# A change to a kernel

A Trainium2 kernel in Tile for eight cores. Each change is traced through the code before it is run; then its result is given, and at the end why.

## The inputs

From the reference program:

~~~python
kernel_name = 'mk_flamingo_gated_d1_seqx_r4_b3d528'
~~~

The reference program's inputs, by name, type and shape, before any split over the cores:

~~~text
x: bfloat16 [4, 512, 256]
ctx_1024: bfloat16 [4, 512, 256]
g_xattn: bfloat16 [1]
g_ffn: bfloat16 [1]
L0_xattn_W_kv: bfloat16 [256, 512]
L0_xattn_W_q: bfloat16 [256, 256]
L0_xattn_W_proj: bfloat16 [256, 256]
L0_xattn_b_proj: bfloat16 [256]
L0_ffn_gate_w: bfloat16 [8, 256]
L0_ffn_w_up: bfloat16 [8, 768, 256]
L0_ffn_w_down: bfloat16 [8, 256, 384]
L0_ffn_sg_gate: bfloat16 [384, 256]
L0_ffn_sg_up: bfloat16 [384, 256]
L0_ffn_sg_down: bfloat16 [256, 384]
~~~

## The kernel

This version passes the check below.

~~~python
import concourse.bass as bass
from concourse import bass_isa, mybir
from concourse.masks import make_identity
BF = mybir.dt.bfloat16
F32 = mybir.dt.float32
ALU = mybir.AluOpType
ACT = mybir.ActivationFunctionType
EPS = 1e-5
SUM_LO = 1e-25
SUM_HI = 1e30
CORES = ("core_a", "core_b", "hbm")
def input_shard_spec():
    return {
        "x": (("core_a", "core_b"), "hbm", None),
        "ctx_1024": (("core_a", "core_b"), None, None),
        "L0_ffn_w_up": (CORES, None, None),
        "L0_ffn_w_down": (CORES, None, None),
    }
def kernel(tc, ins, outs):
    with (
        tc.sbuf_pool(name="const", bufs=1) as cp,
        tc.sbuf_pool(name="work", bufs=2) as wp,
        tc.psum_pool(name="ps_s", bufs=2) as ps_s,
        tc.psum_pool(name="ps_acc", bufs=2) as ps_acc,
        tc.psum_pool(name="ps_w", bufs=2) as ps_w,
        tc.manual_schedule(engines={mybir.EngineType.PE, mybir.EngineType.Activation, mybir.EngineType.DVE, mybir.EngineType.Pool}),
    ):
        body(tc, ins, outs, cp, wp, ps_s, ps_acc, ps_w)
def body(tc, ins, outs, cp, wp, ps_s, ps_acc, ps_w):
    nc = tc.nc
    V, G, A, T, S = nc.vector, nc.gpsimd, nc.scalar, nc.tensor, nc.sync
    out = outs[0]
    n = 128
    def load(eng, shape, src, name):
        t = cp.tile(shape, BF, name=name)
        eng.dma_start(out=t[:], in_=src)
        return t
    x_src = ins["x"][0].rearrange("(t p) d -> p t d", p=128)
    ctx_src = ins["ctx_1024"][0].rearrange("(t p) d -> p t d", p=128)
    kv_src = ins["L0_xattn_W_kv"][:].rearrange("(t p) d -> p t d", p=128)
    x_sb = cp.tile([128, 2, 256], BF, name="x_sb")
    ctx_sb = cp.tile([128, 4, 256], BF, name="ctx_sb")
    wkv = cp.tile([128, 2, 512], BF, name="wkv")
    S.dma_start(out=x_sb[:, 0], in_=x_src[:, 0])
    A.dma_start(out=ctx_sb[:, 0:2], in_=ctx_src[:, 0:2])
    S.dma_start(out=wkv[:, :, 0:256], in_=kv_src[:, :, 0:256])
    A.dma_start(out=ctx_sb[:, 2:4], in_=ctx_src[:, 2:4])
    wq = load(S, [128, 2, 256], ins["L0_xattn_W_q"][:].rearrange("(t p) d -> p t d", p=128), "wq")
    S.dma_start(out=wkv[:, :, 256:512], in_=kv_src[:, :, 256:512])
    S.dma_start(out=x_sb[:, 1], in_=x_src[:, 1])
    up_e = load(S, [128, 6, 256], ins["L0_ffn_w_up"][0].rearrange("(t p) d -> p t d", p=128), "up_e")
    dn_e = load(S, [128, 2, 384], ins["L0_ffn_w_down"][0].rearrange("(t p) f -> p t f", p=128), "dn_e")
    gate_s = load(S, [128, 3, 256], ins["L0_ffn_sg_gate"][:].rearrange("(t p) d -> p t d", p=128), "gate_s")
    up_s = load(S, [128, 3, 256], ins["L0_ffn_sg_up"][:].rearrange("(t p) d -> p t d", p=128), "up_s")
    dn_s = load(S, [128, 2, 384], ins["L0_ffn_sg_down"][:].rearrange("(t p) f -> p t f", p=128), "dn_s")
    wp_sb = load(S, [128, 2, 256], ins["L0_xattn_W_proj"][:].rearrange("(t p) d -> p t d", p=128), "wp_sb")
    bp = cp.tile([128, 256], BF, name="bp")
    G.memset(bp[:], 0.0)
    S.dma_start(out=bp[0:1], in_=ins["L0_xattn_b_proj"][:].unsqueeze(0))
    gw = cp.tile([128, 256], BF, name="gw")
    G.memset(gw[:], 0.0)
    S.dma_start(out=gw[0:8], in_=ins["L0_ffn_gate_w"][:])
    gg = cp.tile([128, 2], BF, name="gg")
    S.dma_start(out=gg[:, 0:1], in_=ins["g_xattn"][:].partition_broadcast(128))
    S.dma_start(out=gg[:, 1:2], in_=ins["g_ffn"][:].partition_broadcast(128))
    ident = cp.tile([128, 128], BF, name="ident")
    make_identity(nc, ident[:])
    nhalf = cp.tile([128, 2], F32, name="nhalf")
    G.memset(nhalf[:], -0.5)
    warm = cp.tile([128, 2], F32, name="warm")
    A.activation(out=warm[:], in_=nhalf[:], func=ACT.Exp)
    mask = cp.tile([128, 8], F32, name="mask")
    G.memset(mask[:], 1.0)
    G.affine_select(out=mask[:], in_=mask[:], compare_op=ALU.is_ge, fill=0.0, base=0, pattern=[[-16, 8]], channel_multiplier=1)
    G.affine_select(out=mask[:], in_=mask[:], compare_op=ALU.is_ge, fill=0.0, base=15, pattern=[[16, 8]], channel_multiplier=-1)
    maskb = cp.tile([128, 8], BF, name="maskb")
    G.tensor_copy(maskb[:], mask[:])
    zer = cp.tile([128, 512], BF, name="zer")
    V.memset(zer[:], 0.0)
    Vp = cp.tile([128, 4, 16, 32], BF, name="Vp")
    sf = cp.tile([128, 4, 512], F32, name="sf")
    pr = cp.tile([128, 4, 512], BF, name="pr")
    mx2 = cp.tile([128, 2, 512], F32, name="mx2")
    oT = cp.tile([128, 128], BF, name="oT")
    onesb = cp.tile([128, 128], BF, name="onesb")
    G.memset(onesb[:], 1.0)
    Va = cp.tile([128, 4, 16, 17], BF, name="Va")
    G.memset(Va[:, :, :, 16:17], 1.0)
    th = cp.tile([128, 2], F32, name="th")
    def rstd_of(mv, k):
        rs = wp.tile([128, 2], F32, name="rs")
        V.tensor_scalar(rs[:, 0:k], mv[:, 0:k, 1], EPS, None, ALU.add)
        G.tensor_tensor(rs[:, 0:k], rs[:, 0:k], nhalf[:, 0:k], ALU.pow)
        return rs
    xn = cp.tile([128, 2, 256], BF, name="xn")
    ln = {}
    def ln1a(t):
        st = wp.tile([128, 1, 6], F32, name="st")
        mv = wp.tile([128, 1, 2], F32, name="mv")
        V.bn_stats(st[:, 0], x_sb[:, t])
        V.bn_aggr(mv[:, 0], st[:, 0])
        ln[t] = mv, rstd_of(mv, 1)
    def ln1b(t):
        mv, rs1 = ln[t]
        V.tensor_scalar(xn[:, t], x_sb[:, t], mv[:, 0, 0:1], rs1[:, 0:1], ALU.subtract, ALU.mult)
    ctxT = cp.tile([128, 2, 512], BF, name="ctxT")
    def ctrans(kh):
        pt = ps_s.tile([128, 2, 2, 128], BF, name="pt", tag="s")
        for k in range(2):
            for c in range(2):
                T.transpose(pt[:, c, k], ctx_sb[:, 2 * kh + k, c * 128 : (c + 1) * 128], ident[:])
        A.copy(ctxT[:, :, kh * 256 : (kh + 1) * 256], pt[:].rearrange("p c k q -> p c (k q)"))
    xnT = cp.tile([128, 2, 256], BF, name="xnT")
    KT = cp.tile([128, 2, 512], BF, name="KT")
    QT = cp.tile([128, 2, 256], BF, name="QT")
    QTm = cp.tile([128, 2, 8, 256], BF, name="QTm")
    def kproj(g, lo, hi, eng):
        pk = ps_w.tile([128, 512], F32, name="pk", tag="w")
        for c in range(2):
            T.matmul(pk[:, lo:hi], lhsT=wkv[:, c, g * 128 : (g + 1) * 128], rhs=ctxT[:, c, lo:hi], start=c == 0, stop=c == 1)
        (A.copy if eng is A else V.tensor_copy)(KT[:, g, lo:hi], pk[:, lo:hi])
    def xtrans(t):
        pt = ps_w.tile([128, 2, 128], BF, name="pt", tag="w")
        for c in range(2):
            T.transpose(pt[:, c], xn[:, t, c * 128 : (c + 1) * 128], ident[:])
        V.tensor_copy(xnT[:, :, t * n : (t + 1) * n], pt[:])
    def qproj(g):
        pq = ps_acc.tile([128, n], F32, name="pq", tag="acc")
        for c in range(2):
            T.matmul(pq[:], lhsT=wq[:, c, g * 128 : (g + 1) * 128], rhs=xnT[:, c, 0:n], start=c == 0, stop=c == 1)
        return pq
    def qproj1():
        pq = ps_w.tile([128, 2, n], F32, name="pq1", tag="w")
        for g in range(2):
            for c in range(2):
                T.matmul(pq[:, g], lhsT=wq[:, c, g * 128 : (g + 1) * 128], rhs=xnT[:, c, n:], start=c == 0, stop=c == 1)
        V.tensor_copy(QT[:, :, n:], pq[:])
    def qmask(g, t, hq, eng, src=None):
        sl = slice(t * n, (t + 1) * n)
        src = QT[:, g, sl] if src is None else src[:]
        hs = slice(4 * hq, 4 * hq + 4)
        eng.tensor_tensor(QTm[:, g, hs, sl], src.unsqueeze(1).to_broadcast([128, 4, n]), maskb[:, hs].unsqueeze(2).to_broadcast([128, 4, n]), ALU.mult)
    def vproj(kk):
        pv = ps_w.tile([128, 2, 256], F32, name="pv", tag="w")
        for j in range(2):
            k = 2 * kk + j
            for c in range(2):
                T.matmul(pv[:, j], lhsT=ctxT[:, c, k * 128 : (k + 1) * 128], rhs=wkv[:, c, 256:512], start=c == 0, stop=c == 1)
        V.tensor_copy(Va[:, 2 * kk : 2 * kk + 2, :, 0:16], pv[:].rearrange("p j (h d) -> p j h d", d=16))
    pes = {}
    Os = [None, None]
    def sunit(ti, u, go=True):
        q, kh = divmod(u, 2)
        g, hq = divmod(q, 2)
        s = ps_s.tile([128, 2, 4, n], F32, name="s", tag="s")
        for j in range(2):
            k = 2 * kh + j
            T.matmul(s[:, j], lhsT=KT[:, g, k * 128 : (k + 1) * 128], rhs=QTm[:, g, 4 * hq : 4 * hq + 4, ti * n : (ti + 1) * n], start=True, stop=True)
        pes[ti, u] = s
        if go:
            eunit(ti, u)
    def eunit(ti, u):
        s = pes[ti, u]
        pe = wp.tile([128, 2, 4, n], BF, name="pe", bufs=8)
        A.activation(out=pe[:], in_=s[:], func=ACT.Exp, scale=0.25)
        pes[ti, u] = pe
    def pvunit(ti, q):
        if q == 0:
            Os[ti] = ps_acc.tile([128, 16, 17], F32, name="O", tag="acc")
        for hh in range(4):
            h = 4 * q + hh
            for k in range(4):
                T.matmul(Os[ti][:, h], lhsT=pes[ti, 2 * q + k // 2][:, k % 2, hh], rhs=Va[:, k, h], start=k == 0, stop=k == 3)
    mine = [cp.tile([128, 768], BF, name=f"mine{k}") for k in range(3)]
    wall = [cp.tile([128, 8, 768], BF, name=f"wall{k}") for k in range(3)]
    wsh = cp.tile([128, 3, 768], BF, name="wsh")
    ofin = [cp.tile([128, 256], BF, name=f"ofin{k}") for k in range(2)]
    oall = [cp.tile([128, 8, 256], BF, name=f"oall{k}") for k in range(2)]
    PIECES = [(0, 0, 128)] + [(1, lo, lo + 32) for lo in (0, 32, 64, 96)]
    gT = cp.tile([128, 2, 8], BF, name="gT")
    def wpiece(dst, gate, up, dn, ft, evac=True):
        pw = ps_w.tile([128, 6, 128], BF, name="pw", tag="w")
        for gu, src in ((0, gate), (1, up)):
            for c in range(2):
                T.transpose(pw[:, 2 * gu + c], src[:, ft, c * 128 : (c + 1) * 128], ident[:])
        for c in range(2):
            T.transpose(pw[:, 4 + c], dn[:, c, ft * 128 : (ft + 1) * 128], ident[:])
        if evac:
            V.tensor_copy(dst, pw[:].rearrange("p a b -> p (a b)"))
        return pw
    with tc.collective(
        replica_groups=[list(range(8))],
        shared_outs=[w[:] for w in wall] + [oall[k][lo:hi] for k, lo, hi in PIECES],
        sems=8,
    ) as cc:
        def own(ft):
            wpiece(mine[ft][:], up_e[:, 0:3], up_e[:, 3:6], dn_e, ft)
            inc = cc.remote_dma_broadcast_einops(wall[ft][:], mine[ft][:], remote_sem=cc.sems[ft], repeat="R p f -> S p R f")
            cc.wait_inc(cc.sems[ft], inc, acquire=[wall[ft][:]])
        def shared(ft, evac=True):
            return wpiece(wsh[:, ft], gate_s, up_s, dn_s, ft, evac)
        def shared_evac(ft, pw):
            V.tensor_copy(wsh[:, ft], pw[:].rearrange("p a b -> p (a b)"))
        def gates():
            pg = ps_w.tile([128, 2, 128], BF, name="pg", tag="w")
            for c in range(2):
                T.transpose(pg[:, c], gw[:, c * 128 : (c + 1) * 128], ident[:])
            V.tensor_copy(gT[:], pg[:, :, 0:8])
        x1s = [cp.tile([128, 256], F32, name=f"x1_{k}") for k in range(2)]
        xTs = [cp.tile([128, 2, n], BF, name=f"xT_{k}") for k in range(2)]
        xcs = [cp.tile([128, 8, 2, n], BF, name=f"xc_{k}") for k in range(2)]
        combs = [cp.tile([128, 8], BF, name=f"comb_{k}") for k in range(2)]
        tmp = {}
        def check(ti):
            sums = Os[ti][:, :, 16]
            cl = wp.tile([128, 16], F32, name="cl")
            V.tensor_scalar(cl[:], sums, SUM_LO, SUM_HI, ALU.max, ALU.min)
            bad = wp.tile([128, 16], BF, name="bad")
            V.tensor_tensor(bad[:], cl[:], sums, ALU.not_equal)
            tmp["bad", ti] = bad
        def flag(ti):
            pn = ps_w.tile([128, 16], F32, name="pn", tag="w")
            T.matmul(pn[:], lhsT=onesb[:], rhs=tmp["bad", ti][:], start=True, stop=True)
            fl = wp.tile([1, 1], mybir.dt.int32, name="fl")
            V.tensor_reduce(fl[:], pn[0:1, :], axis=mybir.AxisListType.X, op=ALU.max)
            tmp["fl", ti] = fl
        def guard(ti):
            reg = nc.values_load(tmp["fl", ti][0:1, 0:1], engines=[mybir.EngineType.PE, mybir.EngineType.Activation, mybir.EngineType.DVE, mybir.EngineType.Pool])
            with tc.If(reg != 0):
                exact(ti, tmp[ti])
        def exact(ti, On):
            V.memset(Vp[:], 0.0)
            V.tensor_copy(Vp[:, :, :, 0:17], Va[:])
            for q in range(4):
                g, hq = divmod(q, 2)
                for k in range(4):
                    ss = ps_w.tile([128, 512], F32, name="ss", tag="w")
                    T.matmul(ss[:], lhsT=KT[:, g, k * 128 : (k + 1) * 128], rhs=QTm[:, g, 4 * hq : 4 * hq + 4, ti * n : (ti + 1) * n], start=True, stop=True)
                    V.tensor_copy(sf[:, k], ss[:])
                V.tensor_tensor(mx2[:], sf[:, 0:2], sf[:, 2:4], ALU.max)
                V.tensor_tensor(mx2[:, 0], mx2[:, 0], mx2[:, 1], ALU.max)
                G.partition_all_reduce(mx2[:, 1], mx2[:, 0], 128, bass_isa.ReduceOp.max)
                V.tensor_tensor(sf[:], sf[:], mx2[:, 1].unsqueeze(1).to_broadcast([128, 4, 512]), ALU.subtract)
                A.activation(out=sf[:], in_=sf[:], func=ACT.Tanh, scale=0.125)
                V.tensor_scalar(sf[:], sf[:], -1.0, 1.0, ALU.mult, ALU.add)
                V.reciprocal(sf[:], sf[:])
                V.tensor_scalar(pr[:], sf[:], 2.0, -1.0, ALU.mult, ALU.add)
                po = ps_w.tile([128, 4, n], F32, name="po", tag="w")
                for k in range(4):
                    T.matmul(po[:], lhsT=Vp[:, k, 4 * q : 4 * q + 4], rhs=pr[:, k], start=k == 0, stop=k == 3)
                for h in range(4):
                    V.tensor_copy(oT[32 * h : 32 * h + 32], po[32 * h : 32 * h + 32, h])
                pt = ps_w.tile([128, 4, 32], BF, name="ptx", tag="w")
                T.transpose(pt[:].rearrange("p h d -> p (h d)"), oT[:], ident[:])
                rx = wp.tile([128, 4, 1], F32, name="rx")
                V.reciprocal(rx[:], pt[:, :, 16:17])
                V.tensor_tensor(On[:, q * 64 : (q + 1) * 64].rearrange("p (h d) -> p h d", d=16), pt[:, :, 0:16], rx[:].to_broadcast([n, 4, 16]), ALU.mult)
        def mid1r(ti):
            rec = wp.tile([128, 16, 1], F32, name="rec")
            V.reciprocal(rec[:], Os[ti][:, :, 16:17])
            tmp[ti] = rec
        def mid1(ti):
            O = Os[ti]
            rec = tmp[ti]
            On = wp.tile([128, 256], BF, name="On")
            V.tensor_tensor(On[:].rearrange("p (h d) -> p h d", d=16), O[:, :, 0:16], rec[:].to_broadcast([n, 16, 16]), ALU.mult)
            tmp[ti] = On
        def copyT(ti, dst, src):
            (V.tensor_copy if ti == 0 else A.copy)(dst, src)
        def mid1b(ti):
            pt = ps_w.tile([128, 2, 128], BF, name="pt2", tag="w")
            for c in range(2):
                T.transpose(pt[:, c], tmp[ti][:, c * 128 : (c + 1) * 128], ident[:])
            OnT = wp.tile([128, 2, n], BF, name="OnT")
            copyT(ti, OnT[:], pt[:])
            tmp[ti] = OnT
        def mid2(ti):
            pp = ps_w.tile([128, 256], F32, name="pp", tag="w")
            T.matmul(pp[:], lhsT=onesb[:], rhs=bp[:], start=True, stop=False)
            for c in range(2):
                T.matmul(pp[:], lhsT=tmp[ti][:, c], rhs=wp_sb[:, c], start=False, stop=c == 1)
            x1 = x1s[ti]
            V.scalar_tensor_tensor(x1[:], pp[:], th[:, 0:1], x_sb[:, ti], ALU.mult, ALU.add)
            st2 = wp.tile([128, 1, 6], F32, name="st2")
            mv2 = wp.tile([128, 1, 2], F32, name="mv2")
            V.bn_stats(st2[:, 0], x1[:])
            V.bn_aggr(mv2[:, 0], st2[:, 0])
            rs2 = rstd_of(mv2, 1)
            tmp[ti] = mv2, rs2
        def mid2b(ti):
            mv2, rs2 = tmp[ti]
            x1 = x1s[ti]
            xn2 = wp.tile([128, 256], BF, name="xn2")
            V.tensor_scalar(xn2[:], x1[:], mv2[:, 0, 0:1], rs2[:, 0:1], ALU.subtract, ALU.mult)
            tmp[ti] = xn2
        def mid3(ti):
            pt = ps_w.tile([128, 2, 128], BF, name="pt3", tag="w")
            for c in range(2):
                T.transpose(pt[:, c], tmp[ti][:, c * 128 : (c + 1) * 128], ident[:])
            V.tensor_copy(xTs[ti][:], pt[:])
        def mid4(ti):
            pl = ps_w.tile([128, 8], F32, name="pl", tag="w")
            for c in range(2):
                T.matmul(pl[:], lhsT=xTs[ti][:, c], rhs=gT[:, c], start=c == 0, stop=c == 1)
            m8 = wp.tile([128, 8], F32, name="m8")
            V.max(m8[:], pl[:])
            nb = wp.tile([128, 1], F32, name="nb")
            V.tensor_scalar(nb[:], m8[:, 0:1], m8[:, 1:2], -0.5, ALU.add, ALU.mult)
            sel = wp.tile([128, 8], F32, name="sel")
            V.tensor_scalar(sel[:], pl[:], m8[:, 1:2], 0.5, ALU.is_ge, ALU.mult)
            sg = wp.tile([128, 8], F32, name="sg")
            A.activation(out=sg[:], in_=pl[:], func=ACT.Tanh, bias=nb[:])
            tmp[ti] = sg, sel
        def mid4b(ti):
            sg, sel = tmp[ti]
            V.scalar_tensor_tensor(combs[ti][:], sg[:], 1.0, sel[:], ALU.add, ALU.mult)
        def mid5(ti, hf, mult=True):
            pc = ps_w.tile([128, 4, n], F32, name="pc", tag="w")
            for q in range(4):
                e = 4 * hf + q
                T.matmul(pc[:, q], lhsT=combs[ti][:, e : e + 1].to_broadcast([n, 128]), rhs=ident[:], start=True, stop=True)
            tmp["pc", ti, hf] = pc
            if not mult:
                return
            for k in range(2):
                mid5k(ti, hf, k)
        def mid5k(ti, hf, k):
            pc = tmp["pc", ti, hf]
            V.tensor_tensor(xcs[ti][:, 4 * hf : 4 * hf + 4, k], pc[:], xTs[ti][:, k].unsqueeze(1).to_broadcast([128, 4, n]), ALU.mult)
        order = [(8, f) for f in range(3)] + [(e, f) for lo in (0, 4) for f in range(3) for e in range(lo, lo + 4)]
        Ys = [None, None]
        hhs = {}
        done = [0, 0]
        def W(e, f):
            return wsh[:, f] if e == 8 else wall[f][:, e]
        def gu_mm(ti, us, big):
            ug = g_mm(ti, us, big)
            u_mm(ti, ug)
            return ug
        def g_mm(ti, us, big=True):
            m = 4 if big else 2
            gu = (ps_s if big else ps_w).tile([128, 2, m, n], F32, name="gu", tag="s" if big else "w")
            for ui, (e, f) in enumerate(us):
                w = W(e, f)
                for k in range(2):
                    T.matmul(gu[:, 0, ui], lhsT=w[:, k * 128 : (k + 1) * 128], rhs=xTs[ti][:, k], start=k == 0, stop=k == 1)
            return us, gu
        def u_mm(ti, ug):
            us, gu = ug
            for ui, (e, f) in enumerate(us):
                w = W(e, f)
                for k in range(2):
                    r = xTs[ti][:, k] if e == 8 else xcs[ti][:, e, k]
                    T.matmul(gu[:, 1, ui], lhsT=w[:, 256 + k * 128 : 256 + (k + 1) * 128], rhs=r, start=k == 0, stop=k == 1)
        def silu(ug):
            us, gu = ug
            nu = len(us)
            h1 = wp.tile([128, 4, n], F32, name="h1", bufs=3)
            A.activation(out=h1[:, :nu], in_=gu[:, 0, :nu], func=ACT.Silu)
            return us, gu, h1
        def mul(ug):
            us, gu, h1 = ug
            nu = len(us)
            hh = wp.tile([128, 4, n], BF, name="hh", bufs=4)
            V.tensor_tensor(hh[:, :nu], h1[:, :nu], gu[:, 1, :nu], ALU.mult)
            return us, hh
        def silu_t(ug):
            us, gu = ug
            nu = len(us)
            tt = wp.tile([128, 4, n], F32, name="tt")
            A.activation(out=tt[:, :nu], in_=gu[:, 0, :nu], func=ACT.Tanh, scale=0.5)
            return us, gu, tt
        def mul_t(ug):
            us, gu, tt = ug
            nu = len(us)
            hh = wp.tile([128, 4, n], BF, name="hh", bufs=4)
            h1 = wp.tile([128, 4, n], F32, name="h1", bufs=3)
            V.scalar_tensor_tensor(h1[:, :nu], tt[:, :nu], 1.0, gu[:, 0, :nu], ALU.add, ALU.mult)
            V.scalar_tensor_tensor(hh[:, :nu], h1[:, :nu], 0.5, gu[:, 1, :nu], ALU.mult, ALU.mult)
            return us, hh
        def y_unit(ti, uh):
            us, hh = uh
            if Ys[ti] is None:
                Ys[ti] = ps_acc.tile([128, 256], F32, name="Y", tag="acc")
            for ui, (e, f) in enumerate(us):
                T.matmul(Ys[ti][:], lhsT=hh[:, ui], rhs=W(e, f)[:, 512:768], start=done[ti] == 0, stop=done[ti] == 26)
                done[ti] += 1
        def fin(ti):
            V.scalar_tensor_tensor(ofin[ti][:], Ys[ti][:], th[:, 1:2], x1s[ti][:], ALU.mult, ALU.add)
            dst = out.rearrange("b (h t) d -> t (b h) d", h=2)
            for j, (k, lo, hi) in enumerate(PIECES):
                if k == ti:
                    inc = cc.remote_dma_broadcast_einops(oall[k][lo:hi], ofin[k][lo:hi], remote_sem=cc.sems[3 + j], repeat="R p f -> S p R f")
                    cc.wait_inc(cc.sems[3 + j], inc, acquire=[oall[k][lo:hi]])
                    S.dma_start(out=dst[k * n + lo : k * n + hi], in_=oall[k][lo:hi])
        def spin(k):
            dm = ps_acc.tile([128, 512], F32, name="dm", tag="acc")
            for _ in range(k):
                T.matmul(dm[:], lhsT=zer[:, 0:128], rhs=zer[:], start=True, stop=True)
        spin(6)
        ln1a(0)
        ln1b(0)
        ctrans(0)
        ctrans(1)
        xtrans(0)
        kproj(0, 0, 256, A)
        pq = qproj(0)
        kproj(0, 256, 512, A)
        qmask(0, 0, 0, V, pq)
        pq1 = qproj(1)
        V.tensor_copy(QT[:, 1, 0:n], pq1[:])
        sunit(0, 0)
        qmask(0, 0, 1, V, pq)
        sunit(0, 1)
        ln1a(1)
        kproj(1, 0, 512, V)
        ln1b(1)
        qmask(1, 0, 0, G)
        qmask(1, 0, 1, G)
        sunit(0, 2)
        vproj(0)
        sunit(0, 3)
        vproj(1)
        xtrans(1)
        sunit(0, 4)
        sunit(0, 5)
        own(0)
        pvunit(0, 0)
        qproj1()
        sunit(0, 6)
        for g in range(2):
            for hq in range(2):
                qmask(g, 1, hq, V if g + hq == 0 else G)
        pvunit(0, 1)
        own(1)
        sunit(0, 7)
        gates()
        own(2)
        sunit(1, 0)
        pvunit(0, 2)
        sunit(1, 1)
        pvunit(0, 3)
        check(0)
        mid1r(0)
        A.activation(out=th[:], in_=gg[:], func=ACT.Tanh)
        sunit(1, 2)
        flag(0)
        mid1(0)
        shared(0)
        guard(0)
        mid1b(0)
        sunit(1, 3)
        mid2(0)
        pvunit(1, 0)
        sunit(1, 4)
        shared(1)
        sunit(1, 5)
        pvunit(1, 1)
        sunit(1, 6)
        mid2b(0)
        mid3(0)
        p2 = shared(2, False)
        mid4(0)
        shared_evac(2, p2)
        sunit(1, 7)
        pvunit(1, 2)
        mid4b(0)
        mid5(0, 0)
        u0 = gu_mm(0, order[0:3], True)
        u0 = silu(u0)
        groups = [order[i : i + 4] for i in range(3, 27, 4)]
        prev = None
        for i, us in enumerate(groups):
            g = g_mm(0, us)
            if i == 0:
                pvunit(1, 3)
            u_mm(0, g)
            g = silu(g)
            if i == 0:
                y0u = mul(u0)
            if i == 1:
                y_unit(0, y0u)
                check(1)
                mid1r(1)
                flag(1)
                mid1(1)
            if i == 2:
                guard(1)
                mid1b(1)
            if i == 5:
                mid3(1)
            cur = mul(g)
            if i == 4:
                mid2b(1)
            if i == 3:
                mid2(1)
            if i == 1:
                mid5(0, 1)
            if i > 0:
                y_unit(0, prev)
            prev = cur
        groups = [order[0:3]] + [order[i : i + 4] for i in range(3, 23, 4)]
        mid4(1)
        a = silu(gu_mm(1, groups[0], True))
        mid4b(1)
        b = g_mm(1, groups[1])
        mid5(1, 0)
        y_unit(0, prev)
        u_mm(1, b)
        b = silu(b)
        a = mul(a)
        fin(0)
        b = mul(b)
        c = g_mm(1, groups[2])
        y_unit(1, a)
        u_mm(1, c)
        c = mul(silu(c))
        mid5(1, 1, False)
        mid5k(1, 1, 0)
        y_unit(1, b)
        d = gu_mm(1, groups[3], True)
        d = mul(silu(d))
        mid5k(1, 1, 1)
        y_unit(1, c)
        prev = d
        for us in groups[4:]:
            cur = mul(silu(gu_mm(1, us, True)))
            y_unit(1, prev)
            prev = cur
        e0 = mul(silu(gu_mm(1, order[23:25], False)))
        e1 = mul(silu(gu_mm(1, order[25:27], False)))
        y_unit(1, prev)
        y_unit(1, e0)
        y_unit(1, e1)
        fin(1)
~~~

## The check

Each version is built for the chip and then run in the instruction-level simulator with its race detector on. The run must end, and the outputs must be finite and agree with the reference within bounds. A version can fail by a data race, a semaphore race, a deadlock, NaN or inf, wrong values, a read of memory that it has not written, or a refusal by the build. The simulator fills memory that was never written with NaN and refuses most reads of bytes that still belong to an earlier tile. Tile gives a tile its slot at its first write; tiles of one tag take their slots in the order in which the code first writes them, while other ready work may be reordered; a deadlock over slots is found when the kernel is built.

## Change 1, to the kernel above

~~~diff
--- before.py
+++ after.py
@@ -229,14 +229,14 @@
             with tc.If(reg != 0):
                 exact(ti, tmp[ti])
         def exact(ti, On):
+            ps = ps_w.tile([128, 512], F32, name="ps", tag="w")
             V.memset(Vp[:], 0.0)
             V.tensor_copy(Vp[:, :, :, 0:17], Va[:])
             for q in range(4):
                 g, hq = divmod(q, 2)
                 for k in range(4):
-                    ss = ps_w.tile([128, 512], F32, name="ss", tag="w")
-                    T.matmul(ss[:], lhsT=KT[:, g, k * 128 : (k + 1) * 128], rhs=QTm[:, g, 4 * hq : 4 * hq + 4, ti * n : (ti + 1) * n], start=True, stop=True)
-                    V.tensor_copy(sf[:, k], ss[:])
+                    T.matmul(ps[:], lhsT=KT[:, g, k * 128 : (k + 1) * 128], rhs=QTm[:, g, 4 * hq : 4 * hq + 4, ti * n : (ti + 1) * n], start=True, stop=True)
+                    V.tensor_copy(sf[:, k], ps[:])
                 V.tensor_tensor(mx2[:], sf[:, 0:2], sf[:, 2:4], ALU.max)
                 V.tensor_tensor(mx2[:, 0], mx2[:, 0], mx2[:, 1], ALU.max)
                 G.partition_all_reduce(mx2[:, 1], mx2[:, 0], 128, bass_isa.ReduceOp.max)
@@ -245,13 +245,12 @@
                 V.tensor_scalar(sf[:], sf[:], -1.0, 1.0, ALU.mult, ALU.add)
                 V.reciprocal(sf[:], sf[:])
                 V.tensor_scalar(pr[:], sf[:], 2.0, -1.0, ALU.mult, ALU.add)
-                po = ps_w.tile([128, 4, n], F32, name="po", tag="w")
                 for k in range(4):
-                    T.matmul(po[:], lhsT=Vp[:, k, 4 * q : 4 * q + 4], rhs=pr[:, k], start=k == 0, stop=k == 3)
+                    T.matmul(ps[:], lhsT=Vp[:, k, 4 * q : 4 * q + 4], rhs=pr[:, k], start=k == 0, stop=k == 3)
                 for h in range(4):
-                    V.tensor_copy(oT[32 * h : 32 * h + 32], po[32 * h : 32 * h + 32, h])
-                pt = ps_w.tile([128, 4, 32], BF, name="ptx", tag="w")
-                T.transpose(pt[:].rearrange("p h d -> p (h d)"), oT[:], ident[:])
+                    V.tensor_copy(oT[32 * h : 32 * h + 32], ps[32 * h : 32 * h + 32, h * n : (h + 1) * n])
+                pt = ps[:, 0:128].rearrange("p (h d) -> p h d", d=32)
+                T.matmul(ps[:, 0:128], lhsT=oT[:], rhs=ident[:], start=True, stop=True)
                 rx = wp.tile([128, 4, 1], F32, name="rx")
                 V.reciprocal(rx[:], pt[:, :, 16:17])
                 V.tensor_tensor(On[:, q * 64 : (q + 1) * 64].rearrange("p (h d) -> p h d", d=16), pt[:, :, 0:16], rx[:].to_broadcast([n, 4, 16]), ALU.mult)
@@ -324,9 +323,14 @@
                 return
             for k in range(2):
                 mid5k(ti, hf, k)
-        def mid5k(ti, hf, k):
+        def mid5k(ti, hf, ep):
             pc = tmp["pc", ti, hf]
-            V.tensor_tensor(xcs[ti][:, 4 * hf : 4 * hf + 4, k], pc[:], xTs[ti][:, k].unsqueeze(1).to_broadcast([128, 4, n]), ALU.mult)
+            V.tensor_tensor(
+                xcs[ti][:, 4 * hf + 2 * ep : 4 * hf + 2 * ep + 2],
+                pc[:, 2 * ep : 2 * ep + 2].unsqueeze(2).to_broadcast([128, 2, 2, n]),
+                xTs[ti][:].unsqueeze(1).to_broadcast([128, 2, 2, n]),
+                ALU.mult,
+            )
         order = [(8, f) for f in range(3)] + [(e, f) for lo in (0, 4) for f in range(3) for e in range(lo, lo + 4)]
         Ys = [None, None]
         hhs = {}
@@ -446,9 +450,10 @@
         sunit(1, 2)
         flag(0)
         mid1(0)
-        shared(0)
+        p0 = shared(0, False)
         guard(0)
         mid1b(0)
+        shared_evac(0, p0)
         sunit(1, 3)
         mid2(0)
         pvunit(1, 0)
@@ -469,38 +474,42 @@
         u0 = gu_mm(0, order[0:3], True)
         u0 = silu(u0)
         groups = [order[i : i + 4] for i in range(3, 27, 4)]
-        prev = None
-        for i, us in enumerate(groups):
-            g = g_mm(0, us)
-            if i == 0:
-                pvunit(1, 3)
-            u_mm(0, g)
-            g = silu(g)
-            if i == 0:
-                y0u = mul(u0)
-            if i == 1:
-                y_unit(0, y0u)
-                check(1)
-                mid1r(1)
-                flag(1)
-                mid1(1)
-            if i == 2:
-                guard(1)
-                mid1b(1)
-            if i == 5:
-                mid3(1)
-            cur = mul(g)
-            if i == 4:
-                mid2b(1)
-            if i == 3:
-                mid2(1)
-            if i == 1:
-                mid5(0, 1)
-            if i > 0:
-                y_unit(0, prev)
-            prev = cur
+        g = g_mm(0, groups[0])
+        pvunit(1, 3)
+        u_mm(0, g)
+        g = silu(g)
+        u0 = mul(u0)
+        h0 = mul(g)
+        g1 = silu(gu_mm(0, groups[1], True))
+        y_unit(0, u0)
+        check(1)
+        mid1r(1)
+        flag(1)
+        mid1(1)
+        mid5(0, 1, False)
+        y_unit(0, h0)
+        g2 = silu(gu_mm(0, groups[2], True))
+        guard(1)
+        mid1b(1)
+        h1 = mul(g1)
+        mid5k(0, 1, 0)
+        mid5k(0, 1, 1)
+        y_unit(0, h1)
+        g3 = silu(gu_mm(0, groups[3], True))
+        h2 = mul(g2)
+        mid2(1)
+        y_unit(0, h2)
+        h3 = mul(g3)
+        g4 = silu(gu_mm(0, groups[4], True))
+        y_unit(0, h3)
+        h4 = mul(g4)
+        mid2b(1)
+        g5 = silu(gu_mm(0, groups[5], True))
+        mid3(1)
+        y_unit(0, h4)
+        mid4(1)
+        prev = mul(g5)
         groups = [order[0:3]] + [order[i : i + 4] for i in range(3, 23, 4)]
-        mid4(1)
         a = silu(gu_mm(1, groups[0], True))
         mid4b(1)
         b = g_mm(1, groups[1])
@@ -517,10 +526,10 @@
         c = mul(silu(c))
         mid5(1, 1, False)
         mid5k(1, 1, 0)
+        mid5k(1, 1, 1)
         y_unit(1, b)
         d = gu_mm(1, groups[3], True)
         d = mul(silu(d))
-        mid5k(1, 1, 1)
         y_unit(1, c)
         prev = d
         for us in groups[4:]:
~~~

### Trace

1. The hunks, in order.
 - `exact`: one F32 tile `ps` [128,512], tag "w", replaces `ss`, `po` and `ptx`. The BF transpose becomes a matmul into `ps[:, 0:128]`.
 - `mid5k`: third argument becomes `ep`. It writes `xcs[ti][:, 4*hf+2*ep : +2]` for both k, from `pc` (PSUM) and `xTs`.
 - `shared(0)` is split: `p0` (tag "w") is evacuated after `guard(0)` and `mid1b(0)`.
 - The ti=0 group loop is unrolled and reordered. `mid5(0,1,False)` leaves `pc` held across `guard(1)`, and `mid4(1)` moves before `mul(g5)`.
 - `mid5k(1,1,1)` moves ahead of `y_unit(1,b)`.

2. `exact`, bytes and flags. `ps` is 512 × 4 = 2048 bytes per partition, one bank, as `ss` was. Score matmuls use `start=True, stop=True`, so each overwrites all 512 columns. Then the four `pr` matmuls start at k=0 and stop at k=3, over the same columns. The PSUM page of the Trainium skill states that `first_mm` clears the whole bank's bits on the written quadrants and overwrites. Only one group is open at a time, so none loses a partial sum. The last matmul writes columns 0 to 127 and only those are read as `pt`.

3. `exact`, indices. `po[32h:32h+32, h]` had columns h·128 to h·128+127, which is `ps[..., h*n:(h+1)*n]`. For h=3 that is 384:512, in range. `lhsT=oT, rhs=ident` gives oT.T @ I, the transpose, now in F32. `pt` is [128,4,32]; column 16 is the sum, and 0:16 the values. Both operands are BF, the output F32 in PSUM: legal. Reads by V of `ps` before the next matmul overwrite are ordered by Tile's dependencies on the one tile. Values match the old form.

4. Do the "w" slots (two) suffice around `guard(0)`? Order of first writes: `pn` (flag 0), `p0`'s `pw`, `ps` inside the If, `pt2`, then `pp`.
 - `pn` is read by the `V.tensor_reduce` in `flag(0)`, before `guard(0)`; its slot is free for `ps`.
 - `p0` keeps the other slot. The old `exact` held `ss`/`po`/`ptx` in rotation, but the new one needs exactly one slot, so no step inside the If waits on `p0`.
 - `pt2` needs a slot while `p0` is held, and on V the `OnT` copy for ti=0 precedes `shared_evac(0, p0)`. Would `pt2` be tied to `p0`'s slot? The allocator takes slots from a free pool, and `ps` has its last access inside the If, so its slot is the one free. A strict rotation by count would instead deadlock here, but nothing printed describes slots that way.
 - `pp` in `mid2(0)` comes after `shared_evac(0, p0)` on V. No cycle.

5. Who reads `wsh[:, 0]` before its evacuation? The first reader is `gu_mm(0, order[0:3], True)`, long after. Closed.

6. "w" slots around `guard(1)`. First writes: `pn` (flag 1), `pc` from `mid5(0,1,False)`, `ps`, `pt2`, `pp`. `pn` is freed by the reduce in `flag(1)`. `pc` holds one slot, `ps` takes the other, then `pt2`. The `pt2` copy for ti=1 runs on A, and V next performs `h1 = mul(g1)` and both `mid5k(0,1,·)`, which need `g1`, `pc` and `xTs[0]`, all written earlier. So `pc` is released whichever slot `pt2` gets. `pp` follows both. No cycle.

7. New `mid5k` shapes. Output `xcs[:, 4hf+2ep : 4hf+2ep+2]` is [128,2,2,128]. `pc[:, 2ep:2ep+2]` is [128,2,128], unsqueezed at 2 to [128,2,1,128], broadcast to [128,2,2,128]; `xTs` [128,2,128] unsqueezed at 1. So element (e,k,t) = pc[e,t]·xT[k,t], as before. hf=1, ep=1 writes experts 6 and 7. Is the operand rank legal? `pc` has three free dims: steps 128, 0, 1. The skill's DVE scalar page gives `s3s3d3_tt` three 3-D patterns, and the SBUF page carries partitions separately in `num_active_channels`, so three free dims fit. Only one input is in PSUM.

8. Is every `xcs` element written before use? `mid5(0,0)` still loops 0,1 as ep, covering experts 0–3. `groups[0..2]` are experts 0–3. `groups[3]` is the first with 4–7, and `g3` comes after both `mid5k(0,1,·)`. For ti=1, `groups[3]` is `order[11:15]`, experts 0–3, f=2; `groups[4]` is `order[15:19]`, experts 4–7, after both `mid5k(1,1,·)`. Complete.

9. "s" slots (two) through the unrolled part. `u0` and `g` hold both. `g1` needs `u0`'s: `mul(u0)` precedes it. `g2` needs `g`'s: `h0` precedes. `g3` needs `g1`'s: `h1` precedes. `g4`: `h2`. `g5`: `h3`. Then `a` needs `g4`'s, with `h4` before, and `b` needs `g5`'s, with `prev = mul(g5)` before. No PE instruction waits on a V instruction placed behind it.

10. Accumulators. `acc`, after `dm` and the two `pq`: O0, O1, Y0, Y1. Y0's first write at `y_unit(0,u0)` needs O0, last read in `mid1(0)`. Y1 needs O1, last read in `mid1(1)`. Count for Y0: 3 + 5·4 (`h0`..`h4`) + 4 (`prev`) = 27, so `start` at done 0 and `stop` at done 26, and `y_unit(0, prev)` still precedes `fin(0)`. `hh` (bufs 4) and `h1` (bufs 3) have no more than about three live.

11. Chain for ti=1: `check`, `mid1r`, `flag`, `mid1`, `guard`, `mid1b`, `mid2`, `mid2b`, `mid3`, `mid4`, `mid4b`; `tmp[1]` is passed on in that order. V runs `mid2b(1)` before PE's `mid3` transposes, and `y_unit(0,h4)` needs `h4`, earlier on V. `mid4(1)`'s `pl` follows, then V's `max`, A's Tanh and `mul(g5)`. `xTs[1]` is written before `gu_mm(1, ...)`. The Python names `h1`, `g` in the body do not collide with the helpers' locals. Collective lines and semaphores are untouched.

12. Weighing. No fault was found in order, shape, values or space. The riskiest access is `pt2` in `mid1b(0)` while `p0` holds a "w" slot; it closes because `ps` is the only "w" tile in `exact` and its slot returns to the free pool. The second risk is the three-free-dim broadcast in `mid5k`, covered by the 3-D pattern. The version is expected to pass.

Verdict before the run: it passes the check (chance of passing: 86 in 100).

### Result

The version passed the check.

## Why change 1 passed

A near version deadlocked:

~~~text
concourse.bass_interp.DeadlockException: Deadlock detected!
Tile ss_470 (needed by I-467, BassTileConditionalBlock from kernel.py::229) is waiting for a slot of tag 'w' of pool 'ps_w' (bufs=2); only 1 of that tag's slots is held (by pw_454), but this control-flow block can't start until as many are free as its body uses.
If the tiles on a line above must be live at the same time, raise bufs= for their tag or give some of them another tag.
Core 0, ins I-607, InstMatmult from kernel.py::273 deadlocked waiting for instruction I-503, InstTensorTensor from kernel.py::257 to complete in instruction I-607
[cut]
~~~

From that version to this one:

~~~diff
--- before.py
+++ after.py
@@ -230,4 +230,5 @@
                 exact(ti, tmp[ti])
         def exact(ti, On):
+            ps = ps_w.tile([128, 512], F32, name="ps", tag="w")
             V.memset(Vp[:], 0.0)
             V.tensor_copy(Vp[:, :, :, 0:17], Va[:])
@@ -235,7 +236,6 @@
                 g, hq = divmod(q, 2)
                 for k in range(4):
-                    ss = ps_w.tile([128, 512], F32, name="ss", tag="w")
-                    T.matmul(ss[:], lhsT=KT[:, g, k * 128 : (k + 1) * 128], rhs=QTm[:, g, 4 * hq : 4 * hq + 4, ti * n : (ti + 1) * n], start=True, stop=True)
-                    V.tensor_copy(sf[:, k], ss[:])
+                    T.matmul(ps[:], lhsT=KT[:, g, k * 128 : (k + 1) * 128], rhs=QTm[:, g, 4 * hq : 4 * hq + 4, ti * n : (ti + 1) * n], start=True, stop=True)
+                    V.tensor_copy(sf[:, k], ps[:])
                 V.tensor_tensor(mx2[:], sf[:, 0:2], sf[:, 2:4], ALU.max)
                 V.tensor_tensor(mx2[:, 0], mx2[:, 0], mx2[:, 1], ALU.max)
@@ -246,11 +246,10 @@
                 V.reciprocal(sf[:], sf[:])
                 V.tensor_scalar(pr[:], sf[:], 2.0, -1.0, ALU.mult, ALU.add)
-                po = ps_w.tile([128, 4, n], F32, name="po", tag="w")
                 for k in range(4):
-                    T.matmul(po[:], lhsT=Vp[:, k, 4 * q : 4 * q + 4], rhs=pr[:, k], start=k == 0, stop=k == 3)
+                    T.matmul(ps[:], lhsT=Vp[:, k, 4 * q : 4 * q + 4], rhs=pr[:, k], start=k == 0, stop=k == 3)
                 for h in range(4):
-                    V.tensor_copy(oT[32 * h : 32 * h + 32], po[32 * h : 32 * h + 32, h])
-                pt = ps_w.tile([128, 4, 32], BF, name="ptx", tag="w")
-                T.transpose(pt[:].rearrange("p h d -> p (h d)"), oT[:], ident[:])
+                    V.tensor_copy(oT[32 * h : 32 * h + 32], ps[32 * h : 32 * h + 32, h * n : (h + 1) * n])
+                pt = ps[:, 0:128].rearrange("p (h d) -> p h d", d=32)
+                T.matmul(ps[:, 0:128], lhsT=oT[:], rhs=ident[:], start=True, stop=True)
                 rx = wp.tile([128, 4, 1], F32, name="rx")
                 V.reciprocal(rx[:], pt[:, :, 16:17])
~~~

The place most likely to break is the `tc.If` in `guard(0)`, entered while `p0 = shared(0, False)` still holds one of the two "w" slots of `ps_w`. `shared_evac(0, p0)` comes only after `guard(0)` and `mid1b(0)`, so `p0` cannot be freed before the block.

The rule comes from the near version's message: a control-flow block "can't start until as many are free as its body uses". There `exact` declared `ss`, `po` and `ptx` under tag "w", so the body used both slots of `bufs=2`. One was held by `pw_454`: `wpiece` alone names a tile `pw`, and `p0`'s is the only one left without its evacuation across a `tc.If`. The block could never start.

In this version `ps = ps_w.tile([128, 512], F32, name="ps", tag="w")` is the only "w" tile in `exact`, so one free slot is enough. `flag(0)` reads `pn` with `V.tensor_reduce` before the block, which leaves that slot. `guard(1)` gains by the same line: `mid5(0, 1, False)` leaves `pc` in a "w" slot across it.

Sharing one bank is sound: each use begins with `start=True`, and only one group is open at a time. In the original kernel `shared(0)` evacuated its `pw` before `guard(0)`, which protected the two-slot body.

On a chip. No chip run of this version is shown, and a pass in the simulator leaves that open.

The trace in hindsight. The forecast was right. Step 4 decided it: `ps` is the body's single "w" slot beside the held `p0`. Its words "no step inside the If waits on `p0`" reach the right need, one slot, though the message shows the count is demanded before the block starts rather than step by step inside it.

Step 9 holds: the "s" order is u0, g, g1, g2, g3, g4, g5, a, b, so alternation between two slots gives the pairs it names. 

Step 4 took slots to come from a free pool and not by strict rotation; the pass, with no slot deadlock there, agrees with it. Step 7's operand rank is settled for the build by the pass.

To carry over. When a tile's evacuation moves past a `tc.If`, count the slots of its tag that the block's body uses and compare them with those still free when the block must start.
